# A change to a kernel

A Trainium2 kernel in raw Bass. Each change is traced through the code before it is run; then its result is given, and at the end why.

## The inputs

From the reference program:

~~~python
kernel_name = 'mk_early_fusion_embed_d4_tok_img256_r4_bb0d10'
~~~

The reference program's inputs, by name, type and shape:

~~~text
x: float32 [128, 1, 224, 224]
x_txt: int32 [128, 128]
L0_tok_W: float32 [7, 64]
L0_tok_b: float32 [64]
L0_txt_emb: float32 [12500, 64]
L0_attn_Wq: float32 [64, 64]
L0_attn_Wk: float32 [64, 64]
L0_attn_Wv: float32 [64, 64]
L0_ffn_gate_w: float32 [64, 16]
L0_ffn_gate_b: float32 [16]
L0_ffn_w1: float32 [16, 64, 128]
L0_ffn_b1: float32 [16, 128]
L0_ffn_w2: float32 [16, 128, 64]
L0_ffn_b2: float32 [16, 64]
L0_ffn_gamma: float32 [64]
L0_ffn_beta: float32 [64]
L1_attn_Wqkv: float32 [64, 192]
L1_attn_Wout: float32 [64, 64]
L1_attn_bout: float32 [64]
L1_attn_gamma: float32 [64]
L1_attn_beta: float32 [64]
L1_ffn_route_id: int32 [64]
L1_ffn_Wi: float32 [128, 64]
L1_ffn_bi: float32 [128]
L1_ffn_Wr: float32 [2, 16, 128, 128]
L1_ffn_br: float32 [2, 16, 128]
L1_ffn_Ws: float32 [2, 1, 128, 128]
L1_ffn_bs: float32 [2, 1, 128]
L1_ffn_Wo: float32 [64, 128]
L1_ffn_bo: float32 [64]
L2_attn_Wq: float32 [64, 64]
L2_attn_Wk: float32 [64, 64]
L2_attn_Wv: float32 [64, 64]
L2_ffn_router_w1: float32 [64, 32]
L2_ffn_router_b1: float32 [32]
L2_ffn_router_w2: float32 [32, 6]
L2_ffn_router_b2: float32 [6]
L2_ffn_expert_w1: float32 [6, 64, 64]
L2_ffn_expert_b1: float32 [6, 64]
L2_ffn_expert_w2: float32 [6, 64, 64]
L2_ffn_expert_b2: float32 [6, 64]
L2_ffn_expert_w3: float32 [6, 64, 64]
L2_ffn_expert_b3: float32 [6, 64]
L3_attn_Wq: float32 [64, 64]
L3_attn_bq: float32 [64]
L3_attn_Wk: float32 [64, 64]
L3_attn_bk: float32 [64]
L3_attn_Wv: float32 [64, 64]
L3_attn_bv: float32 [64]
L3_attn_Wo: float32 [64, 64]
L3_attn_bo: float32 [64]
L3_ffn_router_w: float32 [32, 64]
L3_ffn_router_b: float32 [32]
L3_ffn_W1: float32 [32, 64, 16]
L3_ffn_b1: float32 [32, 16]
L3_ffn_W2: float32 [32, 16, 64]
L3_ffn_b2: float32 [32, 64]
~~~

## The kernel

This version passes the check below. Parts that the changes do not touch are left out, as marked.

~~~python
from contextlib import ExitStack
import numpy as np
import concourse.bass as bass
from concourse import mybir
F32 = mybir.dt.float32
BF16 = mybir.dt.bfloat16
I32 = mybir.dt.int32
ALU = mybir.AluOpType
ACT = mybir.ActivationFunctionType
X = mybir.AxisListType.X
P = 128
BATCH, T, D = 128, 192, 64
IMG, TI, TT = 224, 64, 128
# ... lines 14 to 16 left out
QN = 2 * T
E0, F0 = 16, 128
# ... lines 19 to 24 left out
PACK_A = [("rows", 64), ("cols", 64), ("tok_b", 1), ("ident_a", P)]
PACK_B = [("ident", P), ("centre", P), ("mean", P),
          ("a0_wk", P), ("a0_wq", P), ("a0_wv", P),
          ("f0_gate_w", 2 * E0), ("f0_gate_b", 6 * E0), ("f0_rank", 6 * E0),
          ("f0_w1", E0 * F0), ("f0_b1", E0), ("f0_w2", E0 * D), ("f0_b2", P), ("f0_pick", 2 * E0),
# ... lines 30 to 42 left out
    at, where = 0, {}
# ... lines 44 to 47 left out
class Chip:
    def __init__(self, nc, quads, hidden, psum, eps):
        self.nc, self.quads, self.hidden, self.psum, self.eps = nc, quads, hidden, psum, eps
        self.operand = {}
        self.semaphores = []
    def semaphore(self, name):
# ... lines 54 to 60 left out
        for name, (at, n) in columns(pack)[0].items():
# ... lines 62 to 71 left out
def embedding(chip, images, neighbours):
    nc, op, ident = chip.nc, chip.operand, chip.operand["ident_a"]
    group, side = 16, 8
    with ExitStack() as ctx:
        def sb(n, shape, dt=F32):
            return ctx.enter_context(nc.sbuf_tensor(f"emb_{n}", shape, dt))
        def sem(n):
            return chip.semaphore(f"emb_{n}")
# ... lines 80 to 86 left out
        indexed, pool_passed = sem("indexed"), sem("pool_passed")
# ... lines 88 to 105 left out
        def load(eng, it, half):
            for u in range(2):
# ... lines 108 to 110 left out
                some = images[bass.ds(k * group + 8 * half, 8), :, :, :]
                eng.dma_start(image[:, 2 * u + half, :, :],
                              some.rearrange("i o (p a) c -> p (i o) (a c)", a=2)).then_inc(loaded[2 * u + half], 16)
        @block.sync
        def _(sp):
            loop(sp, lambda it: load(sp, it, 0))
        @block.gpsimd
        def _(pool):
            def body(it):
                for u in range(2):
# ... lines 121 to 123 left out
                    pool.sem_inc(pool_passed, 1)
                    nc.gpsimd.tensor_copy(index[:, u, :], chip.tokens[:, bass.ds(k * group, group)]).then_inc(indexed, 1)
                    pool.wait_ge(indexed, k + 1)
                    pool.sem_inc(pool_passed, 1)
# ... lines 128 to 134 left out
        def _(pe):
            def body(it):
# ... lines 137 to 163 left out
                for u, k in lanes:
                    pe.wait_ge(columns_act, k + 1)
                    pe.wait_ge(columns_dve, k + 1)
                    for rt in range(4):
                        for ch in range(2):
                            filtered = columns_of[:, u, ch, :].rearrange("p (i r c) -> p r i c", r=4, c=side)[:, rt, :, :]
                            last = nc.tensor.matmul(chip.bank(u, 2)[32 * rt:32 * rt + 32, 0:P],
                                                    op["cols"][0:HALF, ch * 32:(ch + 1) * 32], filtered,
# ... lines 172 to 189 left out
        def _(act):
            def body(it):
                lanes = [(u, 2 * it + u) for u in range(2)]
                load(act, it, 1)
                for u, k in lanes:
                    act.wait_ge(rows_done, k + 1)
                    nc.scalar.activation(by_row[:, u, 0, :], chip.bank(u, 0)[:, 0:2 * IMG], ACT.Copy).then_inc(by_row_act, 1)
                for u, k in lanes:
                    act.wait_ge(turned, k + 1)
                    nc.scalar.activation(columns_of[:, u, 0, :], chip.bank(u, 2)[0:HALF, :], ACT.Copy).then_inc(columns_act, 1)
                for u, k in lanes:
                    act.wait_ge(cols_done, k + 1)
                    nc.scalar.activation(maps[:, u, :, :, :, :].rearrange("p h b t r -> p (h b t r)"),
                                         chip.bank(u, 2)[:, 0:P], ACT.Copy).then_inc(maps_ready, 1)
                for u, k in lanes:
                    act.wait_ge(text_turned, k + 1)
                    nc.scalar.activation(pairs_of(k)[:, 0:4, TI:T],
                                         chip.bank(u, 0).rearrange("p (g t) -> p g t", t=TT),
                                         ACT.Copy).then_inc(text_act, 1)
            loop(act, body)
        @block.vector
        def _(dve):
            def body(it):
# ... lines 213 to 224 left out
                for u, k in lanes:
# ... lines 226 to 228 left out
                    for tap, weight in enumerate(TAP_WEIGHTS):
# ... lines 230 to 242 left out
class Norm:
    def __init__(self, chip, ctx, tag, bank=None):
        nc = chip.nc
        self.chip, self.bank = chip, bank or chip.bank
# ... lines 247 to 254 left out
        self.ready = chip.semaphore(f"{tag}_ready")
    def centre(self, u, source):
        c = self.chip
        c.nc.tensor.matmul(self.bank(u, 0)[:, 0:QN], c.operand["centre"], source,
# ... lines 259 to 276 left out
    def scale(self, dve, u, q, out):
        dve.wait_ge(self.rstd_ready, q + 1)
        self.chip.nc.vector.tensor_tensor(out, self.bank(u, 0)[:, 0:QN], self.rstd[:, u, :],
                                          ALU.mult).then_inc(self.ready, 1)
def attention(chip, name, score_scale, value_scale):
    nc, op, ident = chip.nc, chip.operand, chip.operand["ident"]
    with ExitStack() as ctx:
        def sb(n, shape, dt=F32):
            return ctx.enter_context(nc.sbuf_tensor(f"{name}_{n}", shape, dt))
        def sem(n):
            return chip.semaphore(f"{name}_{n}")
        m_t = sb("m_t", [P, P])
        square, centred, log, rstd = sb("square", [P, QN]), sb("centred", [P, QN]), sb("log", [P, QN]), sb("rstd", [P, QN])
        xn = sb("xn", [P, 2, QN])
# ... lines 291 to 300 left out
        m_done, m_ready, cleared, pool_passed = sem("m_done"), sem("m_ready"), sem("cleared"), sem("pool_passed")
# ... lines 302 to 327 left out
        def _(pe):
# ... lines 329 to 335 left out
            def multiply_m(u, q):
                pe.wait_ge(xn_ready, q + 1)
                nc.tensor.matmul(spare, m_t[:, :], xn[:, u, :], start=True, stop=True).then_inc(ym_done, 1)
# ... lines 339 to 374 left out
            def values(u, q):
# ... lines 376 to 379 left out
                for s in range(3):
                    last = nc.tensor.matmul(chip.psum[:, 6, s * P:(s + 1) * P], xn[:, u, s * P:(s + 1) * P],
# ... lines 382 to 410 left out
        def _(act):
# ... lines 412 to 420 left out
            def keep_ym(u, q):
                act.wait_ge(ym_done, q + 1)
                nc.scalar.activation(ym[:, u, :], spare, ACT.Copy).then_inc(ym_ready, 1)
            def keep_turned(u, q):
                act.wait_ge(prob_done, q + 1)
                for s in (0, 2):
                    nc.scalar.activation(prob_t[:, u, s, :], chip.psum[:, 3 * u + s, 0:QN], ACT.Copy).then_inc(prob_act, 1)
            def quad(u, q, more, more2):
# ... lines 429 to 443 left out
                for pair in range(2):
                    last = nc.scalar.activation(even[:, u, 2, pair, :], prob[:, u, 2, pair, :], ACT.Copy,
# ... lines 446 to 448 left out
            nc.scalar.activation(m_t[:, :], spare[:, 0:P], ACT.Copy, scale=score_scale).then_inc(m_ready, 1)
# ... lines 450 to 456 left out
        def _(dve):
# ... lines 458 to 460 left out
            def normed(u, q):
                dve.wait_ge(rstd_ready, q + 1)
                dve.wait_ge(centred_ready, q + 1)
                nc.vector.tensor_tensor(xn[:, u, :], centred[:, :], rstd[:, :], ALU.mult).then_inc(xn_ready, 1)
# ... lines 465 to 471 left out
            def keep_values(u, q):
# ... lines 473 to 475 left out
                for pair in range(2):
                    half = slice(64 * pair, 64 * pair + 64)
                    last = nc.vector.tensor_copy(value_z[half, u, pair, :], slices[half, 1, :])
# ... lines 479 to 508 left out
        def _(pool):
# ... lines 510 to 512 left out
            def spread_queries(u, q):
# ... lines 514 to 516 left out
                pool.sem_inc(pool_passed, 1)
                for b in range(2):
                    half = slice(64 * b, 64 * b + 64)
                    last = nc.gpsimd.tensor_copy(xb[half, u, :, b, :],
                                                 xn[half, u, :].rearrange("p (c t) -> p c t", t=64))
                last.then_inc(xb_ready, 1)
            spread_queries(0, 0)
            loop(pool, lambda u, q, more, more2: spread_queries(1 - u, q + 1) if more else None)
def top_two(chip, dve, step, wait, scores, rank, experts, w, groups=12):
    nc = chip.nc
    def wide(a):
        return a.unsqueeze(2).to_broadcast([P, groups, experts])
    source = scores
    for n, (best, hot) in enumerate(((w["best1"], w["hot1"]), (w["best2"], w["hot2"]))):
        step(nc.vector.tensor_reduce(best[:, :], source, X, ALU.max))
        wait()
        step(nc.vector.tensor_tensor(w["equal"][:, :, :], source, wide(best[:, :]), ALU.is_equal))
        wait()
        step(nc.vector.tensor_tensor(w["ranked"][:, :, :], w["equal"][:, :, :], rank, ALU.mult))
        wait()
        step(nc.vector.tensor_reduce(w["first"][:, :], w["ranked"][:, :, :], X, ALU.max))
        wait()
        step(nc.vector.tensor_tensor(hot[:, :, :], rank, wide(w["first"][:, :]), ALU.is_equal))
        wait()
        if n == 0:
            step(nc.vector.scalar_tensor_tensor(w["rest"][:, :, :], hot[:, :, :], -3e38, source, ALU.mult, ALU.add))
            wait()
            source = w["rest"][:, :, :]
def gates_of_two(chip, dve, step, wait, experts, w, gap_ready, ratio_ready, gates_ready, it, groups=12):
    nc = chip.nc
    def wide(a):
        return a[:, :].unsqueeze(2).to_broadcast([P, groups, experts])
    nc.vector.tensor_tensor(w["gap"][:, :], w["best2"][:, :], w["best1"][:, :], ALU.subtract).then_inc(gap_ready, 1)
    dve.wait_ge(ratio_ready, it + 1)
    step(nc.vector.tensor_scalar(w["whole"][:, :], w["ratio"][:, :], 1.0, None, ALU.add))
    wait()
    step(nc.vector.reciprocal(w["w1"][:, :], w["whole"][:, :]))
    wait()
    step(nc.vector.tensor_tensor(w["w2"][:, :], w["ratio"][:, :], w["w1"][:, :], ALU.mult))
    wait()
    step(nc.vector.tensor_tensor(w["gate1"][:, :, :], w["hot1"][:, :, :], wide(w["w1"]), ALU.mult))
    wait()
    step(nc.vector.tensor_tensor(w["ranked"][:, :, :], w["hot2"][:, :, :], wide(w["w2"]), ALU.mult))
    wait()
    nc.vector.tensor_tensor(w["gate"][:, :, :], w["gate1"][:, :, :], w["ranked"][:, :, :],
                            ALU.add).then_inc(gates_ready, 1)
    dve.wait_ge(gates_ready, it + 1)
def experts0(chip):
    nc, op = chip.nc, chip.operand
    with ExitStack() as ctx:
        def sb(n, shape, dt=F32):
            return ctx.enter_context(nc.sbuf_tensor(f"f0_{n}", shape, dt))
        def sem(n):
            return chip.semaphore(f"f0_{n}")
        rows = 3 * 2 * E0
# ... lines 572 to 577 stand in the diff
        scores = sb("scores", [P, 6, E0])
        work = {n: sb(n, [P, 6, E0]) for n in ("equal", "ranked", "rest", "hot1", "hot2", "gate1", "gate")}
        work |= {n: sb(n, [P, 6]) for n in ("best1", "best2", "first", "gap", "ratio", "whole", "w1", "w2")}
        remains = sb("remains", [P, 2, 3, 2 * E0])
        parts = sb("parts", [P, 3, 3, 2 * E0], BF16)
        parts_t = sb("parts_t", [rows, 2, QN], BF16)
        parts_t32 = sb("parts_t32", [rows, 2, QN])
        ident_b = sb("ident_b", [P, P], BF16)
        pick = sb("pick", [rows, E0, 2, D], BF16)
        hid = sb("hid", [P, 2, 2, QN])
# ... lines 588 to 593 stand in the diff
            sem("gates_ready"), sem("parts_ready"), sem("parts_done"), sem("parts_t_ready"))
        base_done, base_ready = sem("base_done"), sem("base_ready")
        hid_done = [sem(f"hid_done{e}") for e in range(E0)]
        hid_ready = [sem(f"hid_ready{e}") for e in range(E0)]
        expert_done = [sem(f"expert_done{e}") for e in range(E0)]
        share_ready = [sem(f"share_ready{e}") for e in range(E0)]
        spread_done = [sem(f"spread_done{e}") for e in range(E0)]
        spread_ready = [sem(f"spread_ready{e}") for e in range(E0)]
        added = sem("added")
        yg_ready, h_ready = sem("yg_ready"), sem("h_ready")
        def at_start(q):
            return isinstance(q, int) and q == 0
        def loop(eng, quad):
            def both(it, last):
                for u in range(2):
                    quad(u, 2 * it + u, not (last and u == 1))
            pairs = chip.quads // 2
            both(0, pairs == 1)
            if pairs > 2:
                with eng.Fori(1, pairs - 1) as it:
                    both(it, False)
            if pairs > 1:
                both(pairs - 1, True)
        block = ctx.enter_context(nc.Block())
        @block.tensor
        def _(pe):
            def score(u, q):
                pe.wait_ge(norm.ready, q + 1)
                for j in range(3):
                    last = nc.tensor.matmul(chip.psum[:, 7, 2 * E0 * j:2 * E0 * (j + 1)],
                                            xn[:, u, j * P:(j + 1) * P], op["f0_gate_w"], start=True, stop=True)
                last.then_inc(scored, 1)
            def turn_gates(q):
                pe.wait_ge(parts_ready, q + 1)
                for j in range(3):
                    last = nc.tensor.matmul(chip.psum[0:rows, 6, j * P:(j + 1) * P],
                                            parts[:, j, :, :].rearrange("p a e -> p (a e)"), ident_b[:, :],
                                            start=True, stop=True)
                last.then_inc(parts_done, 1)
            def hidden(u, q, e):
                if e >= 2:
# ... lines 635 to 644 stand in the diff
                if not at_start(q):
                    pe.wait_ge(share_ready[E0 - 1], q)
                nc.tensor.matmul(chip.psum[:, 4, 0:QN], op["f0_b2"][0:rows, :], parts_t32[:, u, :],
                                 start=True, stop=True).then_inc(base_done, 1)
            def output(u, q, e):
                if e:
                    pe.wait_ge(share_ready[e - 1], q + 1)
                else:
                    pe.wait_ge(base_ready, q + 1)
                pe.wait_ge(hid_ready[e], q + 1)
                for b in range(2):
                    last = nc.tensor.matmul(chip.psum[64 * b:64 * b + 64, 4, 0:QN], op["f0_w2"][:, e * D:(e + 1) * D],
                                            hid[:, e % 2, b, :], start=True, stop=True)
                last.then_inc(expert_done[e], 1)
            def spread_gates(u, q, e):
                if e:
                    pe.wait_ge(spread_ready[e - 1], q + 1)
                elif not at_start(q):
                    pe.wait_ge(spread_ready[E0 - 1], q)
                nc.tensor.matmul(chip.psum[:, 5, 0:QN], pick[:, e, :, :].rearrange("p b d -> p (b d)"),
                                 parts_t[:, u, :], start=True, stop=True).then_inc(spread_done[e], 1)
            def quad(u, q, more):
                for e in range(E0):
                    hidden(u, q, e)
                    if e == 0:
                        base(u, q)
                    spread_gates(u, q, e)
                    if e == 1 and not at_start(q):
                        pe.wait_ge(added, E0 * q)
                        post.centre(1 - u, y[:, 1 - u, :])
                    if e == 2 and not at_start(q):
                        post.average(pe, 1 - u, q - 1)
                    if e == 5 and more:
                        if not at_start(q):
                            pe.wait_ge(post.ready, q)
                        norm.centre(1 - u, chip.h_quad(q + 1))
                    if e == 6 and more:
                        norm.average(pe, 1 - u, q + 1)
                    if e == 8 and more:
                        score(1 - u, q + 1)
                    if e:
                        output(u, q, e - 1)
                if more:
                    turn_gates(q + 1)
                output(u, q, E0 - 1)
            pe.wait_ge(set_up, 2)
            norm.centre(0, chip.h_quad(0))
# ... lines 692 to 697 stand in the diff
            post.average(pe, 1, chip.quads - 1)
        @block.scalar
        def _(act):
            nc.scalar.preload_act_table_set("natural_log_exp_and_others")
            def exponentiate(q):
                act.wait_ge(gap_ready, q + 1)
                nc.scalar.activation(work["ratio"][:, :], work["gap"][:, :], ACT.Exp).then_inc(ratio_ready, 1)
            def keep_gates(u, q):
# ... lines 706 to 713 stand in the diff
                    elif not at_start(q):
                        act.wait_ge(expert_done[E0 - 2 + e], q)
                    for b in range(2):
                        last = nc.scalar.activation(hid[:, e % 2, b, :], chip.psum[:, 2 * (e % 2) + b, 0:QN], ACT.Relu,
                                                    bias=op["f0_b1"][:, e:e + 1])
                    last.then_inc(hid_ready[e], 1)
                    act.wait_ge(spread_done[e], q + 1)
                    if e >= 2:
                        act.wait_ge(share_ready[e - 2], q + 1)
                    elif not at_start(q):
                        act.wait_ge(share_ready[E0 - 2 + e], q)
                    nc.scalar.activation(spread[:, e % 2, :], chip.psum[:, 5, 0:QN], ACT.Copy).then_inc(spread_ready[e], 1)
                    if e == 1 and not at_start(q):
                        post.squares(act, 1 - u, q - 1)
                    if e == 3 and not at_start(q):
                        post.logs(act, 1 - u, q - 1)
                        post.powers(act, 1 - u, q - 1)
                    if e == 5 and more:
                        norm.squares(act, 1 - u, q + 1)
                    if e == 6 and more:
                        norm.logs(act, 1 - u, q + 1)
                        norm.powers(act, 1 - u, q + 1)
                    if e == 11 and more:
                        exponentiate(q + 1)
                if more:
                    keep_gates(1 - u, q + 1)
            norm.squares(act, 0, 0)
            norm.logs(act, 0, 0)
# ... lines 742 to 747 stand in the diff
            post.powers(act, 1, chip.quads - 1)
        @block.vector
        def _(dve):
            nc.vector.tensor_copy(ident_b[:, :], op["ident"]).then_inc(set_up, 1)
            nc.vector.tensor_copy(pick[:, :, :, :].rearrange("p e b d -> p (e b) d"),
                                  op["f0_pick"][0:rows, :].unsqueeze(2).to_broadcast([rows, 2 * E0, D])
                                  ).then_inc(set_up, 1)
            def gates(q, between):
                link = [0]
                def step(instruction):
                    instruction.then_inc(steps[link[0]], 1)
                def wait():
                    dve.wait_ge(steps[link[0]], q + 1)
                    link[0] += 1
                    if link[0] % 5 == 0:
                        between()
                dve.wait_ge(scored, q + 1)
                flat = scores[:, :, :]
                step(nc.vector.tensor_tensor(flat.rearrange("p g e -> p (g e)"), chip.psum[:, 7, 0:6 * E0],
                                             op["f0_gate_b"], ALU.add))
                wait()
                top_two(chip, dve, step, wait, flat, op["f0_rank"].rearrange("p (g e) -> p g e", e=E0), E0, work, 6)
                gates_of_two(chip, dve, step, wait, E0, work, gap_ready, ratio_ready, gates_ready, q, 6)
                gate = work["gate"][:, :, :].rearrange("p (j b) e -> p j (b e)", b=2)
                if not at_start(q):
                    dve.wait_ge(parts_done, q)
                step(nc.vector.tensor_copy(parts[:, :, 0, :], gate))
                wait()
                step(nc.vector.tensor_tensor(remains[:, 0, :, :], gate, parts[:, :, 0, :], ALU.subtract))
                wait()
                step(nc.vector.tensor_copy(parts[:, :, 1, :], remains[:, 0, :, :]))
                wait()
                nc.vector.tensor_tensor(parts[:, :, 2, :], remains[:, 0, :, :], parts[:, :, 1, :],
                                        ALU.subtract).then_inc(parts_ready, 1)
            def finish(u, q):
                yield post.scale(dve, u, q, yn[:, u, :])
                dve.wait_ge(post.ready, q + 1)
                yield nc.vector.tensor_scalar(yg[:, u, :], yn[:, u, :], op["f0_gamma"], op["f0_beta"],
# ... lines 786 to 791 stand in the diff
                    e = at[0]
                    at[0] += 1
                    dve.wait_ge(expert_done[e], q + 1)
                    dve.wait_ge(spread_ready[e], q + 1)
                    if e >= 2 or not at_start(q):
# ... lines 797 to 802 stand in the diff
                while at[0] < 8:
                    share_of_next_expert()
                    if at[0] >= 4:
                        next(closing, None)
                    if at[0] == 7 and more:
                        norm.scale(dve, 1 - u, q + 1, xn[:, 1 - u, :])
                if more:
                    gates(q + 1, share_of_next_expert)
                while at[0] < E0:
# ... lines 812 to 829 stand in the diff
    with ExitStack() as ctx:
        def sb(n, shape, dt=F32):
            return ctx.enter_context(nc.sbuf_tensor(f"a1_{n}", shape, dt))
        def sem(n):
            return chip.semaphore(f"a1_{n}")
        norm = Norm(chip, ctx, "a1_norm", lambda u, i: chip.psum[:, 4 + i, :])
        post = Norm(chip, ctx, "a1_post", lambda u, i: chip.psum[:, 6 + i, :])
        xn = sb("xn", [P, QN])
        value = sb("value", [P, QN])
        query = sb("query", [P, 3, P])
        peak, total, inverse = sb("peak", [P, 2]), sb("total", [P, 2]), sb("inverse", [P, 2])
        key = sb("key", [P, QN])
        key_t = sb("key_t", [P, 2, P])
        key_z = sb("key_z", [P, 2, P])
        outer = sb("outer", [P, 2, P])
        o = sb("o", [P, QN])
        spread_o = sb("spread", [P, 2, 2, 8, T])
        y, yn, yg = sb("y", [P, QN]), sb("yn", [P, QN]), sb("yg", [P, QN])
        cleared = sem("cleared")
        projected, value_ready, query_ready = sem("projected"), sem("value_ready"), sem("query_ready")
        peak_ready, key_ready, inverse_ready = sem("peak_ready"), sem("key_ready"), sem("inverse_ready")
        key_done, key_t_ready, key_z_ready = sem("key_done"), sem("key_t_ready"), sem("key_z_ready")
        outer_done, outer_ready = sem("outer_done"), sem("outer_ready")
        o_done, o_ready, spread_ready = sem("o_done"), sem("o_ready"), sem("spread_ready")
        mixed, y_ready, yg_ready, h_ready = sem("mixed"), sem("y_ready"), sem("yg_ready"), sem("h_ready")
        def bank(i):
            return chip.psum[:, i, 0:QN]
        def at_start(q):
            return isinstance(q, int) and q == 0
        def loop(eng, quad):
            turns = chip.quads // 2
            def both(it, last):
                for u in range(2):
                    quad(u, 2 * it + u, not (last and u == 1), not last)
            both(0, turns == 1)
            if turns > 2:
                with eng.Fori(1, turns - 1) as it:
                    both(it, False)
            if turns > 1:
                both(turns - 1, True)
        block = ctx.enter_context(nc.Block())
        @block.tensor
        def _(pe):
            def centre(q):
                if not at_start(q):
                    pe.wait_ge(norm.ready, q)
                norm.centre(0, chip.h_quad(q))
            def project(q):
                pe.wait_ge(norm.ready, q + 1)
                if not at_start(q):
                    pe.wait_ge(o_ready, q)
                    pe.wait_ge(outer_ready, q)
                    pe.wait_ge(key_z_ready, q)
                nc.tensor.matmul(bank(1), op["a1_wk"], xn[:, :], start=True, stop=True)
                nc.tensor.matmul(bank(2), op["a1_wv"], xn[:, :], start=True, stop=True)
                for j in range(3):
                    last = nc.tensor.matmul(bank(3)[:, j * P:(j + 1) * P], xn[:, j * P:(j + 1) * P],
# ... lines 887 to 920 left out
            def post_centre(q):
                pe.wait_ge(y_ready, q + 1)
                if not at_start(q):
                    pe.wait_ge(post.ready, q)
# ... lines 925 to 959 left out
        def _(act):
# ... lines 961 to 964 left out
            def keep_queries(q):
                act.wait_ge(projected, q + 1)
                nc.scalar.activation(query[:, :, :], bank(3).rearrange("p (s e) -> p s e", s=3),
                                     ACT.Copy, scale=D ** -0.5).then_inc(query_ready, 1)
            def key_exp(q):
                act.wait_ge(peak_ready, q + 1)
                for pair in range(2):
                    cols = slice(pair * T, (pair + 1) * T)
                    last = nc.scalar.activation(key[:, cols], bank(1)[:, cols], ACT.Exp,
                                                bias=peak[:, pair:pair + 1], accum_out=total[:, pair:pair + 1])
                last.then_inc(key_ready, 1)
            def keep_turned(q):
                act.wait_ge(key_done, q + 1)
                nc.scalar.activation(key_t[:, :, :], bank(1)[:, 0:2 * P].rearrange("p (g d) -> p g d", g=2),
                                     ACT.Copy).then_inc(key_t_ready, 1)
            def keep_o(q):
                act.wait_ge(o_done, q + 1)
                nc.scalar.activation(o[:, :], bank(1), ACT.Copy).then_inc(o_ready, 1)
# ... lines 983 to 1018 left out
        def _(dve):
# ... lines 1020 to 1026 left out
            def keep_turned(q):
# ... lines 1028 to 1030 left out
                for pair in range(2):
                    half = slice(64 * pair, 64 * pair + 64)
                    last = nc.vector.tensor_copy(key_z[half, pair, :], bank(2)[half, 0:P])
# ... lines 1034 to 1048 left out
            def finish(q):
# ... lines 1050 to 1052 left out
                dve.wait_ge(post.ready, q + 1)
# ... lines 1054 to 1057 left out
            def quad(u, q, more, more2):
# ... lines 1059 to 1063 left out
                if more2:
                    norm.scale(dve, 0, q + 2, xn[:, :])
                if not at_start(q):
                    finish(q - 1)
            norm.scale(dve, 0, 0, xn[:, :])
# ... lines 1069 to 1071 left out
            norm.scale(dve, 0, 1, xn[:, :])
# ... lines 1073 to 1075 left out
def routed(chip):
    nc, op = chip.nc, chip.operand
    with ExitStack() as ctx:
        def sb(n, shape, dt=F32):
            return ctx.enter_context(nc.sbuf_tensor(f"f1_{n}", shape, dt))
        def sem(n):
            return chip.semaphore(f"f1_{n}")
        norm = Norm(chip, ctx, "f1_norm", lambda u, i: chip.psum[:, 6 + i, :])
        xn = sb("xn", [P, 2, QN])
# ... lines 1085 to 1112 left out
        def _(pe):
            def centre(u, q):
                if not below(q, 1):
                    pe.wait_ge(norm.ready, q)
                norm.centre(u, chip.h_quad(q))
            def enter(u, q):
                pe.wait_ge(norm.ready, q + 1)
                if not below(q, 2):
                    pe.wait_ge(h_ready, q - 1)
                for b in range(2):
                    half = slice(64 * b, 64 * b + 64)
                    last = nc.tensor.matmul(chip.psum[:, b, 0:QN], op["f1_wi"][half, :], xn[half, u, :],
# ... lines 1125 to 1162 left out
        def _(act):
# ... lines 1164 to 1187 left out
        def _(dve):
# ... lines 1189 to 1196 left out
            def quad(u, q, more2):
# ... lines 1198 to 1205 left out
                if more2:
                    norm.scale(dve, u, q + 2, xn[:, u, :])
            for q in range(2):
                norm.scale(dve, q, q, xn[:, q, :])
# ... lines 1210 to 1213 left out
        def _(pool):
# ... lines 1215 to 1233 left out
def experts2(chip):
    nc, op = chip.nc, chip.operand
    with ExitStack() as ctx:
        def sb(n, shape, dt=F32):
            return ctx.enter_context(nc.sbuf_tensor(f"f2_{n}", shape, dt))
        def sem(n):
            return chip.semaphore(f"f2_{n}")
# ... lines 1241 to 1244 left out
        norm = Norm(chip, ctx, "f2_norm", lambda u, i: chip.psum[:, 6 + i, :])
        xn = sb("xn", [P, 2, 2, QN])
# ... lines 1247 to 1262 left out
        def by_step(n):
            return [[sem(f"{n}{s}_{b}") for b in range(2)] for s in range(step_count)]
# ... lines 1265 to 1294 left out
        def _(pe):
            def route(v, q, parity):
                pe.wait_ge(norm.ready, q + 1)
                nc.tensor.matmul(chip.psum[0:2 * R2, 7, 0:QN], op["f2_rw1"], xn[:, parity, v, :],
# ... lines 1299 to 1361 left out
            def body(it, parity, more):
                for s in range(step_count):
                    k, v = s % pairs, s // pairs
                    for b in range(2):
                        half = slice(64 * b, 64 * b + 64)
                        wait_step(pe, hid1_ready, earlier(s, 1, it), b)
                        nc.tensor.matmul(chip.psum[:, b, 0:QN], op["f2_w1"][half, k * P:(k + 1) * P],
                                         xn[half, parity, v, :], start=True, stop=True).then_inc(hid1_done[s][b], 1)
# ... lines 1370 to 1398 left out
        def _(act):
# ... lines 1400 to 1424 left out
            def body(it, parity, more):
                for s in range(step_count):
# ... lines 1427 to 1443 left out
                    if s == gate_lag - 1:
                        act.wait_ge(parts_done, it + 1)
                        for copy in (parts_t, parts_t32):
                            for v in range(2):
                                nc.scalar.activation(copy[:, v, :], chip.psum[64 * v:64 * v + rows, 4, 0:QN],
                                                     ACT.Copy).then_inc(parts_t_ready, 1)
# ... lines 1450 to 1457 left out
        def _(dve):
            nc.vector.tensor_copy(ident_b[:, :], op["ident"]).then_inc(set_up, 1)
            nc.vector.tensor_copy(pick[:, :, :, :].rearrange("p k b (e d) -> p (k b e) d", d=D),
                                  op["f2_pick"][0:rows, :].unsqueeze(2).to_broadcast([rows, 2 * E2, D])
# ... lines 1462 to 1475 left out
            def choose(it, between):
                step, wait = links(it, 0, between)
                def wide(a):
                    return a[:, :].unsqueeze(2).to_broadcast([P, 12, E2])
# ... lines 1480 to 1487 left out
                nc.vector.tensor_tensor(shift[:, :, :], flat, wide(top), ALU.subtract).then_inc(shift_ready, 1)
# ... lines 1489 to 1497 left out
            def gates(it, between):
# ... lines 1499 to 1505 left out
                step(nc.vector.tensor_tensor(remains[:, :, :], gate, parts[:, :, 0, :], ALU.subtract))
# ... lines 1507 to 1509 left out
                nc.vector.tensor_tensor(parts[:, :, 2, :], remains[:, :, :], parts[:, :, 1, :],
                                        ALU.subtract).then_inc(parts_ready, 1)
# ... lines 1512 to 1526 left out
            def body(it, parity, more):
                products = [(s, b) for s in range(step_count) for b in range(2)]
                def multiply():
# ... lines 1530 to 1535 left out
                    if more and (s, b) == (1, 0):
                        norm.scale(dve, 0, 2 * it + 2, xn[:, 1 - parity, 0, :])
                    if more and (s, b) == (2, 1):
                        norm.scale(dve, 1, 2 * it + 3, xn[:, 1 - parity, 1, :])
# ... lines 1540 to 1546 left out
            for v in range(2):
                norm.scale(dve, v, v, xn[:, 0, v, :])
# ... lines 1549 to 1556 left out
def heads_attention(chip):
# ... lines 1558 to 1560 left out
    with ExitStack() as ctx:
        def sb(n, shape, dt=F32):
            return ctx.enter_context(nc.sbuf_tensor(f"a3_{n}", shape, dt))
        def sem(n):
            return chip.semaphore(f"a3_{n}")
        square, centred, log, rstd = sb("square", [P, QN]), sb("centred", [P, QN]), sb("log", [P, QN]), sb("rstd", [P, QN])
        xn = sb("xn", [P, 2, QN])
# ... lines 1568 to 1580 left out
        cleared, pool_passed = sem("cleared"), sem("pool_passed")
# ... lines 1582 to 1617 left out
        def _(pe):
# ... lines 1619 to 1623 left out
            def queries(u, q):
                pe.wait_ge(xn_ready, q + 1)
                nc.tensor.matmul(spare, op["a3_wq"], xn[:, u, :], start=True, stop=True).then_inc(query_done, 1)
            def keys(u, q):
                pe.wait_ge(query_ready, q + 1)
                nc.tensor.matmul(spare, op["a3_wk"], xn[:, u, :], start=True, stop=True).then_inc(key_done, 1)
            def values(u, q):
                pe.wait_ge(key_ready, q + 1)
                for s in range(3):
                    last = nc.tensor.matmul(spare[:, s * P:(s + 1) * P], xn[:, u, s * P:(s + 1) * P],
# ... lines 1634 to 1724 left out
        def _(act):
            nc.scalar.preload_act_table_set("natural_log_exp_and_others")
            def keep_centre(q):
# ... lines 1728 to 1731 left out
                nc.scalar.activation(centred[:, :], spare, ACT.Copy).then_inc(centre_kept, 1)
# ... lines 1733 to 1740 left out
            def keep_turned(step):
# ... lines 1742 to 1748 left out
                for s in (0, 2):
                    nc.scalar.activation(prob_t[:, h % 2, s, :], turned_of(h, s), ACT.Copy).then_inc(prob_act[h], 1)
            def round_mix(q):
                act.wait_ge(mixed[HEADS3 - 1], q + 1)
                nc.scalar.activation(mix_b[:, :], chip.psum[:, 6, 0:QN], ACT.Copy).then_inc(mix_b_ready, 1)
            def quad(u, q, more, more2):
                for h in heads:
# ... lines 1756 to 1766 left out
                    for pair in range(2):
                        last = nc.scalar.activation(even[:, h % 2, 2, pair, :], prob[:, h % 2, 2, pair, :], ACT.Copy,
# ... lines 1769 to 1784 left out
        def _(dve):
            def normed(u, q):
                dve.wait_ge(rstd_ready, q + 1)
                nc.vector.tensor_tensor(xn[:, u, :], centred[:, :], rstd[:, :], ALU.mult).then_inc(xn_ready, 1)
# ... lines 1789 to 1794 left out
            def keep_values(u, q):
# ... lines 1796 to 1800 left out
                for b in range(2):
# ... lines 1802 to 1806 left out
                    for pair in range(2):
                        half = slice(64 * pair, 64 * pair + 64)
                        last = nc.vector.tensor_tensor(heads_of(value_z[half, u, pair, :]), slices[half, 1, b, :, :],
                                                       bv[half, b, :, :], ALU.add)
# ... lines 1811 to 1862 left out
        def _(pool):
            nc.gpsimd.memset(value[:, :, :, :], 0.0).then_inc(cleared, 1)
            nc.gpsimd.memset(value_z[:, :, :, :], 0.0).then_inc(cleared, 1)
            def spread_queries(u, q):
# ... lines 1867 to 1869 left out
                pool.sem_inc(pool_passed, 1)
# ... lines 1871 to 1881 left out
def experts3(chip):
    nc, op, ident = chip.nc, chip.operand, chip.operand["ident"]
    groups = E3 * F3 // P
    with ExitStack() as ctx:
        def sb(n, shape, dt=F32):
            return ctx.enter_context(nc.sbuf_tensor(f"f3_{n}", shape, dt))
        def sem(n):
            return chip.semaphore(f"f3_{n}")
        norm = Norm(chip, ctx, "f3_norm", lambda u, i: chip.psum[:, 6 + i, :])
        xn = sb("xn", [P, 2, QN])
# ... lines 1892 to 1924 left out
        def _(pe):
            def route(u, q):
                pe.wait_ge(norm.ready, q + 1)
                for j in range(3):
                    for b in range(2):
                        last = nc.tensor.matmul(chip.psum[:, 7, (2 * j + b) * E3:(2 * j + b + 1) * E3],
                                                xn[:, u, j * P:(j + 1) * P],
# ... lines 1932 to 1939 left out
            def hidden(u, q, g):
# ... lines 1941 to 1946 left out
                for b in range(2):
                    half = slice(64 * b, 64 * b + 64)
                    nc.tensor.matmul(chip.psum[:, 2 * (g % 2) + b, 0:QN], op["f3_w1"][half, g * P:(g + 1) * P],
                                     xn[half, u, :], start=True, stop=False)
                if g == 0:
                    pe.wait_ge(hot_b_ready, q + 1)
                for b in range(2):
                    half = slice(64 * b, 64 * b + 64)
                    last = nc.tensor.matmul(chip.psum[:, 2 * (g % 2) + b, 0:QN], shut[half, g * P:(g + 1) * P],
                                            hot_b[half, u, :], start=False, stop=True)
# ... lines 1957 to 2008 left out
        def _(act):
            nc.scalar.preload_act_table_set("natural_log_exp_and_others")
            def keep_choice(u, q):
                act.wait_ge(hot_done, q + 1)
                nc.scalar.activation(hot_b[:, u, :], chip.psum[:, 6, 0:QN], ACT.Copy).then_inc(hot_b_ready, 1)
                nc.scalar.activation(hot_t[:, u, :], chip.psum[:, 6, 0:QN], ACT.Copy).then_inc(hot_t_ready, 1)
            def keep_tokens(u, q, it):
# ... lines 2016 to 2018 left out
                nc.scalar.activation(tokens[:, u, :, :, :], chip.psum[:, 5, 0:QN]
                                     .rearrange("p (j b d) -> p j b d", j=3, b=2), ACT.Copy).then_inc(tokens_ready, 1)
# ... lines 2021 to 2044 left out
        def _(dve):
# ... lines 2046 to 2048 left out
            def wide(a):
                return a[:, :].unsqueeze(2).to_broadcast([P, 6, E3])
# ... lines 2051 to 2071 left out
            def quad(u, q, it, more):
                for g in range(groups):
# ... lines 2074 to 2082 left out
                    if g == 0 and more:
                        norm.scale(dve, 1 - u, q + 1, xn[:, 1 - u, :])
                    if g == 2 and more:
                        choose(q + 1)
            norm.scale(dve, 0, 0, xn[:, 0, :])
# ... lines 2088 to 2091 left out
        def _(sp):
            def quad(u, q, it, more):
                sp.wait_ge(tokens_ready, q + 1)
                for chunk, rows, pair, t in ((0, slice(0, 128), 0, 0), (1, slice(0, 64), 0, 128),
                                             (1, slice(64, 128), 1, 0), (2, slice(0, 128), 1, 64)):
# ... lines 2097 to 2102 left out
def build(nc, images, tokens, neighbours, embed, pack_a, pack_b, pack_c, routes, out, quads=BATCH // 4):
    with ExitStack() as ctx:
        def sb(n, shape, dt=F32):
            return ctx.enter_context(nc.sbuf_tensor(f"{n}_sbuf", shape, dt))
# ... lines 2107 to 2109 left out
        psum = ctx.enter_context(nc.psum_tensor("psum", [P, 8, 512], F32))
        chip = Chip(nc, quads, hidden, psum, eps)
# ... lines 2112 to 2114 left out
        chip.routes = sb("routes", [1, E1 * 4], I32)
        chip.out = out
        loaded = ctx.enter_context(nc.semaphore("loaded"))
        with ExitStack() as first:
# ... lines 2119 to 2122 left out
            with nc.Block() as block:
                @block.vector
                def _(dve):
                    nc.vector.memset(eps[:, :], EPS)
                @block.sync
                def _(sp):
# ... lines 2129 to 2138 left out
        with nc.Block() as block:
            @block.sync
            def _(sp):
# ... lines 2142 to 2149 left out
        with nc.Block() as block:
            @block.sync
            def _(sp):
# ... lines 2153 to 2168 left out
def diagonal(a, rows=64, cols=None):
    cols = a.shape[1] if cols is None else cols
    out = np.zeros((P, 2 * cols), np.float32)
    for b in range(2):
        out[b * rows:b * rows + a.shape[0], b * cols:b * cols + a.shape[1]] = a
# ... lines 2174 to 2176 left out
def filters():
# ... lines 2178 to 2184 left out
        at = (np.arange(8)[:, None] + 0.5) * step - 0.5
        w = np.maximum(0, 1 - np.abs(at - np.arange(n)[None, :]) / step)
        return w / w.sum(axis=1, keepdims=True)
    low = haar(IMG, 1)
    return np.stack([resize(56) @ haar(HALF, 1) @ low, resize(56) @ haar(HALF, -1) @ low,
                     resize(112) @ low, resize(112) @ haar(IMG, -1)])
# ... lines 2191 to 2193 left out
    for name, (at, n) in where.items():
# ... lines 2195 to 2199 left out
def pack_operands(**w):
# ... lines 2201 to 2203 left out
    parts = {
        "rows": f.reshape(32, HALF, 2).transpose(1, 2, 0).reshape(HALF, 64),
        "cols": f.reshape(32, 2, HALF).transpose(2, 1, 0).reshape(HALF, 64),
# ... lines 2207 to 2216 left out
    parts |= {
        "f0_gate_w": diagonal(w["L0_ffn_gate_w"]), "f0_gate_b": spread(w["L0_ffn_gate_b"]),
        "f0_rank": spread(np.arange(E0, 0, -1)),
        "f0_w1": twice(w["L0_ffn_w1"].transpose(1, 0, 2).reshape(D, -1)),
        "f0_b1": w["L0_ffn_b1"].T,
        "f0_w2": w["L0_ffn_w2"].transpose(1, 0, 2).reshape(F0, -1),
        "f0_b2": np.tile(diagonal(w["L0_ffn_b2"], rows=E0)[0:2 * E0], (3, 1)),
        "f0_pick": np.tile(np.eye(2 * E0).reshape(2 * E0, 2, E0).transpose(0, 2, 1).reshape(2 * E0, -1), (3, 1)),
# ... lines 2225 to 2252 left out
        "f3_rw": diagonal(w["L3_ffn_router_w"].T, cols=64),
# ... lines 2254 to 2261 left out
    for e in range(E2):
        half = slice(64 * (e % 2), 64 * (e % 2) + 64)
        w2[e // 2, half, half] = w["L2_ffn_expert_w2"][e]
# ... lines 2265 to 2291 left out
~~~

## The check

Each version is built for the chip and then run in the instruction-level simulator with its race detector on. The run must end, and the outputs must be finite and agree with the reference within bounds. A version can fail by a data race, a semaphore race, a deadlock, NaN or inf, wrong values, a read of memory that it has not written, or a refusal by the build. The simulator fills memory that was never written with NaN and refuses most reads of bytes that still belong to an earlier tile. The race detector takes semaphore waits and drains, with what follows from them, as order. Queue order serves between TensorE's matmuls and transposes, except in the row-tile case below; on another engine it does not order a compute instruction's write after an earlier compute instruction's read, whatever the distance. It also counts as data races, when nothing orders them, two engines on one PSUM bank and 32-partition quadrant, reads included; two matmuls from different row tiles of one tiling mode into one bank and quadrant; and two Pool instructions in which different Q7 cores both read or both write the same 16 partitions, the cores being counted from each operand's start partition. A wait on an engine's compute instruction covers its earlier compute instructions. Most reads of SBUF or PSUM bytes last written under another tensor's name are refused, padding included.

## Change 1, to the kernel above

~~~diff
--- before.py
+++ after.py
@@ -572,6 +572,12 @@
         norm = Norm(chip, ctx, "f0_norm", lambda u, i: chip.psum[:, 6 + i, :])
         post = Norm(chip, ctx, "f0_post", lambda u, i: chip.psum[:, 6 + i, :])
         xn = sb("xn", [P, 2, QN])
+        x_high, x_middle, x_low = (sb(n, [P, QN], BF16) for n in ("x_high", "x_middle", "x_low"))
+        x_rest = sb("x_rest", [P, QN])
+        x_parts = sb("x_parts", [P, 2, 2, 2, QN], BF16)
+        w_rest = sb("w_rest", [P, E0 * F0])
+        w_high, w_middle = sb("w_high", [P, E0 * F0], BF16), sb("w_middle", [P, E0 * F0], BF16)
+        w_mixed = sb("w_mixed", [P, 2, E0 * F0], BF16)
         y = sb("y", [P, 2, QN])
         yn = sb("yn", [P, 2, QN])
         yg = sb("yg", [P, 2, QN])
@@ -588,6 +594,9 @@
         spread = sb("spread", [P, 2, QN])
         share = sb("share", [P, 2, QN])
         set_up, scored = sem("set_up"), sem("scored")
+        w_split, w_swapped, x_split, pool_passed = sem("w_split"), sem("w_swapped"), sem("x_split"), sem("pool_passed")
+        x_splits = 4
+        x_placed_act, x_placed_dve = sem("x_placed_act"), sem("x_placed_dve")
         steps = [sem(f"step{n}") for n in range(23)]
         gap_ready, ratio_ready = sem("gap_ready"), sem("ratio_ready")
         gates_ready, parts_ready, parts_done, parts_t_ready = (
@@ -635,10 +644,14 @@
                     pe.wait_ge(hid_ready[e - 2], q + 1)
                 elif not at_start(q):
                     pe.wait_ge(hid_ready[E0 - 2 + e], q)
+                if e == 0:
+                    pe.wait_ge(x_placed_act, 4 * q + 4)
+                    pe.wait_ge(x_placed_dve, 2 * q + 2)
                 for b in range(2):
-                    half = slice(64 * b, 64 * b + 64)
-                    last = nc.tensor.matmul(chip.psum[:, 2 * (e % 2) + b, 0:QN], op["f0_w1"][half, e * F0:(e + 1) * F0],
-                                            xn[half, u, :], start=True, stop=True)
+                    cols = slice(e * F0, (e + 1) * F0)
+                    for n, (w, x) in enumerate(((w_high[:, cols], 0), (w_middle[:, cols], 0), (w_mixed[:, b, cols], 1))):
+                        last = nc.tensor.matmul(chip.psum[:, 2 * (e % 2) + b, 0:QN], w, x_parts[:, u, b, x, :],
+                                                start=(n == 0), stop=(n == 2))
                 last.then_inc(hid_done[e], 1)
             def base(u, q):
                 pe.wait_ge(parts_t_ready, 2 * q + 2)
@@ -692,6 +705,8 @@
             norm.average(pe, 0, 0)
             score(0, 0)
             turn_gates(0)
+            pe.wait_ge(w_split, 5)
+            pe.wait_ge(w_swapped, 2)
             loop(pe, quad)
             pe.wait_ge(added, E0 * chip.quads)
             post.centre(1, y[:, 1, :])
@@ -706,8 +721,17 @@
                 act.wait_ge(parts_done, q + 1)
                 for copy in (parts_t, parts_t32):
                     nc.scalar.activation(copy[:, u, :], chip.psum[0:rows, 6, 0:QN], ACT.Copy).then_inc(parts_t_ready, 1)
+            def place_parts(u, q, part, source, ready):
+                act.wait_ge(x_split, x_splits * q + ready)
+                for b in range(2):
+                    nc.scalar.activation(x_parts[64 - 64 * b:128 - 64 * b, u, b, part, :],
+                                         source[64 * b:64 * b + 64, :], ACT.Copy).then_inc(x_placed_act, 1)
             def quad(u, q, more):
                 for e in range(E0):
+                    if e == 13 and more:
+                        place_parts(1 - u, q + 1, 0, x_middle, 3)
+                    if e == 14 and more:
+                        place_parts(1 - u, q + 1, 1, x_low, 4)
                     act.wait_ge(hid_done[e], q + 1)
                     if e >= 2:
                         act.wait_ge(expert_done[e - 2], q + 1)
@@ -742,6 +766,12 @@
             norm.powers(act, 0, 0)
             exponentiate(0)
             keep_gates(0, 0)
+            act.wait_ge(w_split, 1)
+            for b in range(2):
+                half = slice(64 - 64 * b, 128 - 64 * b)
+                nc.scalar.activation(w_mixed[half, b, :], w_high[half, :], ACT.Copy).then_inc(w_swapped, 1)
+            place_parts(0, 0, 0, x_middle, 3)
+            place_parts(0, 0, 1, x_low, 4)
             loop(act, quad)
             post.squares(act, 1, chip.quads - 1)
             post.logs(act, 1, chip.quads - 1)
@@ -786,6 +816,12 @@
                                               ALU.mult, ALU.add).then_inc(yg_ready, 1)
                 dve.wait_ge(yg_ready, q + 1)
                 yield nc.vector.tensor_tensor(chip.h_quad(q), chip.h_quad(q), yg[:, u, :], ALU.add)
+            def place_high(u, q):
+                dve.wait_ge(x_split, x_splits * q + 1)
+                for b in range(2):
+                    half = slice(64 * b, 64 * b + 64)
+                    nc.vector.tensor_copy(x_parts[half, u, b, :, :], x_high[half, :].unsqueeze(1)
+                                          .to_broadcast([64, 2, QN])).then_inc(x_placed_dve, 1)
             def quad(u, q, more):
                 at = [0]
                 def share_of_next_expert():
@@ -797,6 +833,8 @@
                         dve.wait_ge(added, E0 * q + e - 1)
                     nc.vector.tensor_tensor(share[:, e % 2, :], chip.psum[:, 4, 0:QN], spread[:, e % 2, :],
                                             ALU.mult).then_inc(share_ready[e], 1)
+                    if e == 11 and more:
+                        place_high(1 - u, q + 1)
                 dve.wait_ge(base_done, q + 1)
                 nc.vector.tensor_tensor(y[:, u, :], chip.psum[:, 4, 0:QN], xn[:, u, :], ALU.add).then_inc(base_ready, 1)
                 closing = iter(()) if at_start(q) else finish(1 - u, q - 1)
@@ -812,18 +850,45 @@
                     share_of_next_expert()
             norm.scale(dve, 0, 0, xn[:, 0, :])
             gates(0, lambda: None)
+            place_high(0, 0)
+            nc.vector.tensor_copy(w_high[:, :], op["f0_w1"]).then_inc(w_split, 1)
+            dve.wait_ge(w_split, 1)
+            nc.vector.tensor_tensor(w_rest[:, :], op["f0_w1"], w_high[:, :], ALU.subtract).then_inc(w_split, 1)
+            dve.wait_ge(w_split, 2)
+            nc.vector.tensor_copy(w_middle[:, :], w_rest[:, :]).then_inc(w_split, 1)
+            dve.wait_ge(w_split, 3)
+            for b in range(2):
+                half = slice(64 * b, 64 * b + 64)
+                nc.vector.tensor_tensor(w_mixed[half, b, :], w_rest[half, :], w_middle[half, :],
+                                        ALU.subtract).then_inc(w_split, 1)
             loop(dve, quad)
             for _ in finish(1, chip.quads - 1):
                 pass
         @block.gpsimd
         def _(pool):
+            def split(u, q):
+                pool.wait_ge(norm.ready, q + 1)
+                pool.sem_inc(pool_passed, 1)
+                yield nc.gpsimd.tensor_copy(x_high[:, :], xn[:, u, :]).then_inc(x_split, 1)
+                pool.wait_ge(x_split, x_splits * q + 1)
+                yield nc.gpsimd.tensor_tensor(x_rest[:, :], xn[:, u, :], x_high[:, :], ALU.subtract).then_inc(x_split, 1)
+                pool.wait_ge(x_split, x_splits * q + 2)
+                pool.sem_inc(pool_passed, 1)
+                yield nc.gpsimd.tensor_copy(x_middle[:, :], x_rest[:, :]).then_inc(x_split, 1)
+                pool.wait_ge(x_split, x_splits * q + 3)
+                yield nc.gpsimd.tensor_tensor(x_low[:, :], x_rest[:, :], x_middle[:, :], ALU.subtract).then_inc(x_split, 1)
             def quad(u, q, more):
+                splitting = split(1 - u, q + 1) if more else iter(())
                 pool.wait_ge(base_ready, q + 1)
                 for e in range(E0):
                     if e:
                         pool.wait_ge(added, E0 * q + e)
                     pool.wait_ge(share_ready[e], q + 1)
                     nc.gpsimd.tensor_tensor(y[:, u, :], y[:, u, :], share[:, e % 2, :], ALU.add).then_inc(added, 1)
+                    if e >= E0 // 2:
+                        next(splitting, None)
+            for _ in split(0, 0):
+                pass
             loop(pool, quad)
 def linear_attention(chip):
     nc, op, ident = chip.nc, chip.operand, chip.operand["ident"]
~~~

### Trace

1. The hunks in order.
 - Buffers: `x_high`, `x_middle`, `x_low` (bf16, [P,384]), `x_rest`, `x_parts` [P,2,2,2,384] bf16, `w_rest` fp32, `w_high`, `w_middle`, `w_mixed` bf16.
 - Semaphores: `w_split`, `w_swapped`, `x_split`, `pool_passed`, `x_placed_act`, `x_placed_dve`.
 - PE `hidden`: two waits at `e == 0`; each bank `2*(e%2)+b` takes three K=128 bf16 matmuls instead of one K=64 fp32.
 - PE prologue: waits for `w_split` 5 and `w_swapped` 2.
 - ACT: `place_parts`, called at e=13 and e=14 and in the prologue; copies into `w_mixed`.
 - DVE: `place_high`, called at share 11 and in the prologue; the weight split.
 - Pool: generator `split`, whose four pieces run at e=8..11 and once in full before the loop.

2. Arithmetic. For b=0, `place_high` fills partitions 0:64 of both parts with the high piece. `place_parts` fills `x_parts[64 - 64 * b:128 - 64 * b, u, b, part, :]`, partitions 64:128, with middle (part 0) and low (part 1) taken from source partitions 0:64. b=1 mirrors this. `f0_w1` is `twice(...)`, and the old code used either half for its own b, so both halves serve as weights. The first two matmuls give Wh(xh+xm) and Wm(xh+xm). For the third, `w_mixed[half, b]` holds the low weight beside xh, and the other half holds Wh beside xl. The sum lacks only Wm·xl, Wl·xm and Wl·xl, about 2^-24 relative or less. Values close.

3. Legality. Matmul operands are both bf16, [128,128] by [128,384]; 384 fp32 columns are 1536 bytes, within one bank. `start=(n == 0)` clears the bank's bits and the next two add; each bank holds one open group. The Trainium skill requires a matching partition for two SBUF inputs of a Vector instruction; `w_rest[half]` and `w_middle[half]` start alike. The ACT copies in `place_parts` read partition 0 and write 64 or the reverse, one input each. Pool touches SBUF only. Mixed fp32 and bf16 subtraction into bf16 already occurs on DVE in `parts[:, :, 2]`; the printed lines hold no Pool case, a small residual doubt.

4. First writes. Before quad 0, x slot u=0 gets four ACT and two DVE copies; PE waits `4 * q + 4` = 4 and `2 * q + 2` = 2. Slot 1 is filled during quad 0 and awaited at 8 and 4. `w_split` counts 1 (high), 2 (rest), 3 (middle), then 4 and 5 (two low halves), so 5 covers all DVE weight writes; `w_swapped` 2 covers the ACT halves. ACT and DVE write opposite 64-partition halves of each `w_mixed` and `x_parts` block. Every byte has a writer under its own name before its read.

5. Prologue deadlock? DVE runs `gates(0)`, needing ACT `exponentiate(0)`; then `place_high(0, 0)` needs `x_split` 1, from Pool after `norm.ready` 1, which DVE's scale gave earlier. ACT's `keep_gates(0, 0)` needs PE `turn_gates(0)`, which PE issues before its new waits. ACT then needs `w_split` 1 and `x_split` 3 and 4. No cycle.

6. Deadlock in quad q? Pool's e=8 piece waits `norm.ready` q+2, given by DVE when `at[0] == 7`, before share 8. The gates chain counts waits: 1 + 6 + 5 = 12 before the ratio, so shares 8 and 9 run at links 5 and 10; five more give 17, and three for the parts give 20, so shares 10 and 11 run at links 15 and 20. The ratio needs ACT e=11, which needs `share_ready[9]`: available. 
 ACT e=13 waits `x_split` 4(q+1)+3, Pool's e=10 piece, after share 10, which needs `expert_done[10]` from PE's trip 11 and ACT's spread 10. ACT e=14 waits 4(q+1)+4, Pool's e=11 piece, after share 11; that needs PE's trip 12, `hid_ready[11]` and `spread_ready[11]`. None depends on ACT's blocked work. DVE's `place_high` after share 11 needs only Pool's e=8 piece. It closes; the last quad has `more` false, so nothing waits for quad 32.

7. Do Pool's scratch buffers get overwritten early? Quad q+1 writes `x_high` at e=8. Its DVE reader ran after share 11 of quad q, and Pool has waited `share_ready[8]` of quad q+1, a later DVE instruction. `x_middle` is rewritten at e=10 and `x_low` at e=11; their ACT readers ran at e=13 and e=14 of quad q. Pool's `share_ready[10]` follows DVE's wait on `spread_ready[10]` of quad q+1, a later ACT instruction. `x_rest` is Pool only; its last reader, at e=11, is covered by `added` waits from e=13 on, since a wait covers earlier instructions. All Pool operands start at partition 0, so cores keep their own rows. Reads after writes inside `split` have `x_split` waits. Closed.

8. Does `x_parts` slot 1-u get overwritten while PE reads it? Its readers are quad q-1's hidden matmuls. ACT at e=13 of quad q has waited `hid_done[12]` of quad q, later on PE. DVE at share 11 has waited `expert_done[11]` of quad q, also later. The same paths order each engine's write after its previous write of that slot.

9. Pool is a new reader of `xn`. DVE's scale writes slot 1-u for q+1 in quad q; Pool read that slot for q-1 at e=8 and e=9 of quad q-2, or in the prologue. DVE's share 6 waited `added` 16q+5, whose Pool add follows those reads. PE's `score` readers are covered by the `scored` wait. For slot 0 rewritten in quad 1, `split(0, 0)` precedes every `added`. Closed.

10. Semaphore order. `x_split` rises only on Pool, each of steps 1 to 3 awaited by Pool itself; step 4 is covered by the `added` wait at e=13 before the next quad's first piece. `x_placed_act` and `x_placed_dve` for q+1 are raised after waits on quad q's PE work, which follows PE's waits for q. `w_split` is raised by DVE alone; ACT's 1 and DVE's 1, 2, 3 each have one meeting increment. `pool_passed` has no waiter. No ambiguity.

11. Space. Growth is 2304 + 1536 + 6144 + 8192 + 8192 + 8192 = 34560 bytes per partition. The packs' full widths are left out, so the total cannot be formed. Six semaphores join roughly 175 listed or implied ones in this layer, under the 256 on the core, of which some are reserved.

12. Weighing. No fault follows from the printed lines. The riskiest access is Pool's rewrite of `x_middle` while ACT may still copy it; `share_ready[10]`, reached through `dve.wait_ge(spread_ready[e], q + 1)`, closes it. Unseen space and the Pool dtype mix keep some doubt. The forecast is a pass.

Verdict before the run: it passes the check (chance of passing: 83 in 100).

### Result

The version passed the check.

## Why change 1 passed

A near version failed with a data race:

~~~text
RaceCondition: Serialization hazard (Pool instruction with Q7 core 4 reading SBUF partitions 64-79 then Pool instruction with Q7 core 0 reading SBUF partitions 64-79): the earlier instruction is Pool instruction #232 and engine Pool is only synchronized with Pool instructions through #231 when the current instruction issues; two Q7 cores both reading, or both writing, the same 16 SBUF partitions at the same time can corrupt data and hang the Pool engine (seen on trn2 hardware). Make the Pool engine wait for the earlier instruction's completion before it issues the current one.
Earlier instruction:
[cut]
~~~

From that version to this one (the hunks that bear on the fault; 6 others are left out):

~~~diff
--- before.py
+++ after.py
@@ -720,6 +722,15 @@
                 for copy in (parts_t, parts_t32):
                     nc.scalar.activation(copy[:, u, :], chip.psum[0:rows, 6, 0:QN], ACT.Copy).then_inc(parts_t_ready, 1)
+            def place_parts(u, q, part, source, ready):
+                act.wait_ge(x_split, x_splits * q + ready)
+                for b in range(2):
+                    nc.scalar.activation(x_parts[64 - 64 * b:128 - 64 * b, u, b, part, :],
+                                         source[64 * b:64 * b + 64, :], ACT.Copy).then_inc(x_placed_act, 1)
             def quad(u, q, more):
                 for e in range(E0):
+                    if e == 13 and more:
+                        place_parts(1 - u, q + 1, 0, x_middle, 3)
+                    if e == 14 and more:
+                        place_parts(1 - u, q + 1, 1, x_low, 4)
                     act.wait_ge(hid_done[e], q + 1)
                     if e >= 2:
@@ -804,4 +817,10 @@
                 dve.wait_ge(yg_ready, q + 1)
                 yield nc.vector.tensor_tensor(chip.h_quad(q), chip.h_quad(q), yg[:, u, :], ALU.add)
+            def place_high(u, q):
+                dve.wait_ge(x_split, x_splits * q + 1)
+                for b in range(2):
+                    half = slice(64 * b, 64 * b + 64)
+                    nc.vector.tensor_copy(x_parts[half, u, b, :, :], x_high[half, :].unsqueeze(1)
+                                          .to_broadcast([64, 2, QN])).then_inc(x_placed_dve, 1)
             def quad(u, q, more):
                 at = [0]
@@ -847,20 +869,13 @@
             def split(u, q):
                 pool.wait_ge(norm.ready, q + 1)
-                low, high = slice(0, 64), slice(64, 128)
-                moves = (
-                    lambda: nc.gpsimd.tensor_copy(x_high[:, :], xn[:, u, :]),
-                    lambda: nc.gpsimd.tensor_tensor(x_rest[:, :], xn[:, u, :], x_high[:, :], ALU.subtract),
-                    lambda: nc.gpsimd.tensor_copy(x_middle[:, :], x_rest[:, :]),
-                    lambda: nc.gpsimd.tensor_copy(x_parts[low, u, 0, :, :], x_high[low, :].unsqueeze(1).to_broadcast([64, 2, QN])),
-                    lambda: nc.gpsimd.tensor_copy(x_parts[high, u, 1, :, :], x_high[high, :].unsqueeze(1).to_broadcast([64, 2, QN])),
-                    lambda: nc.gpsimd.tensor_copy(x_parts[high, u, 0, 0, :], x_middle[low, :]),
-                    lambda: nc.gpsimd.tensor_copy(x_parts[low, u, 1, 0, :], x_middle[high, :]),
-                    lambda: nc.gpsimd.tensor_tensor(x_parts[high, u, 0, 1, :], x_rest[low, :], x_middle[low, :], ALU.subtract),
-                    lambda: nc.gpsimd.tensor_tensor(x_parts[low, u, 1, 1, :], x_rest[high, :], x_middle[high, :], ALU.subtract))
-                for n, move in enumerate(moves):
-                    if n:
-                        pool.wait_ge(x_split, split_steps * q + n)
-                    pool.sem_inc(pool_passed, 1)
-                    yield move().then_inc(x_split, 1)
+                pool.sem_inc(pool_passed, 1)
+                yield nc.gpsimd.tensor_copy(x_high[:, :], xn[:, u, :]).then_inc(x_split, 1)
+                pool.wait_ge(x_split, x_splits * q + 1)
+                yield nc.gpsimd.tensor_tensor(x_rest[:, :], xn[:, u, :], x_high[:, :], ALU.subtract).then_inc(x_split, 1)
+                pool.wait_ge(x_split, x_splits * q + 2)
+                pool.sem_inc(pool_passed, 1)
+                yield nc.gpsimd.tensor_copy(x_middle[:, :], x_rest[:, :]).then_inc(x_split, 1)
+                pool.wait_ge(x_split, x_splits * q + 3)
+                yield nc.gpsimd.tensor_tensor(x_low[:, :], x_rest[:, :], x_middle[:, :], ALU.subtract).then_inc(x_split, 1)
             def quad(u, q, more):
                 splitting = split(1 - u, q + 1) if more else iter(())
@@ -871,5 +886,5 @@
                     pool.wait_ge(share_ready[e], q + 1)
                     nc.gpsimd.tensor_tensor(y[:, u, :], y[:, u, :], share[:, e % 2, :], ALU.add).then_inc(added, 1)
-                    if e >= E0 - split_steps:
+                    if e >= E0 // 2:
                         next(splitting, None)
             for _ in split(0, 0):
~~~

The easiest place to break was Pool. The split runs between the `y` adds, and the loop issues each piece right after an add whose completion nothing has awaited yet.

The version holds because every operand in `split` is whole, as in `nc.gpsimd.tensor_copy(x_middle[:, :], x_rest[:, :])`. It starts at partition 0, so each Q7 core touches the same 16 partitions in every one of these instructions and in the add. The moves between halves went to ACT (`place_parts`), and the high copies to DVE (`place_high`).

The near version did those moves on Pool, with operands such as `x_high[high, :]`. Cores are counted from the operand's start, so core 0 reads partitions 64-79 there, which core 4 reads in the full-width add. `pool.wait_ge(x_split, split_steps * q + n)` waits only for the previous move, not for the add issued after it. That fits "only synchronized with Pool instructions through #231" with #232 as the earlier instruction.

The message is cut and does not name the pair. Likely it is the `e` = 11 add followed by the copy of `x_high[high, :]`. The deciding rule comes from the check and the message: two Q7 cores must not both read, or both write, the same 16 partitions unordered.

On a chip. No chip run of this version is shown, and a pass in the simulator leaves that open.

The trace in hindsight. The forecast was right. Step 7 decided it: "All Pool operands start at partition 0, so cores keep their own rows." Step 12 instead ranked the `x_middle` rewrite as riskiest.

No step's conclusion is false, but one count in step 11 has no support in the printed lines. Recounted: 34560 bytes, 12, 17 and 20 links, 16q+5 all hold.

Step 11 rests on a guess: "roughly 175" semaphores. The lines printed for this layer show 132 before the change, plus whatever two `Norm` objects create. It forms no space total, because the packs' widths are left out. The pass settles both doubts for the build, and step 3's about Pool subtracting bf16 from fp32 into bf16.

To carry over. When Pool work with half-partition operands is interleaved with full-width Pool work, map Q7 cores from each operand's start partition, and check that a wait covers the instruction issued immediately before, not just the previous one of the same chain.
